# A change to a kernel

A Trainium2 kernel in Tile for eight cores. Each change is traced through the code before it is run; then its result is given, and at the end why.

## The inputs

From the reference program:

~~~python
kernel_name = 'mk_vit_tower_d1_tok_img1024_r4_361add'
~~~

The reference program's inputs, by name, type and shape, before any split over the cores:

~~~text
x: bfloat16 [16, 1, 1024, 256]
L0_tok_W1: bfloat16 [256, 128]
L0_tok_b1: bfloat16 [128]
L0_tok_W2: bfloat16 [128, 1]
L0_tok_b2: bfloat16 [1]
L0_attn_W_k: bfloat16 [256, 256]
L0_attn_W_v: bfloat16 [256, 256]
L0_attn_W_q: bfloat16 [256, 256]
L0_ffn_W1: bfloat16 [8, 1024, 256]
L0_ffn_b1: bfloat16 [8, 1024]
L0_ffn_W2: bfloat16 [8, 256, 1024]
L0_ffn_b2: bfloat16 [8, 256]
~~~

## The kernel

This version passes the check below.

~~~python
import concourse.bass as bass
import concourse.tile as tile
from concourse import mybir
from concourse.libnrt import PhysicalAddress, get_dma_mask_from_physical, logical_to_physical_core_id
from concourse.masks import make_identity
F32 = mybir.dt.float32
BF = mybir.dt.bfloat16
AF = mybir.ActivationFunctionType
OP = mybir.AluOpType
ET = mybir.EngineType
T = 16
D = 256
NH = 16
HW = 1024
def input_shard_spec():
    c = ("core_a", "core_b", "hbm")
    return {
        "x": (None, None, c, None),
        "L0_ffn_W1": (c, None, None),
        "L0_ffn_b1": (c, None),
        "L0_ffn_W2": (c, None, None),
        "L0_ffn_b2": (c, None),
    }
def kernel(tc, ins, outs):
    nc = tc.nc
    x = ins["x"]
    out = outs[0]
    PE, ACT, DVE, POOL = nc.tensor, nc.scalar, nc.vector, nc.gpsimd
    BATCHES = [(0, 3), (3, 6), (6, 9), (9, 11), (11, 12), (12, 13), (13, 14), (14, 15), (15, 16)]
    GROUPS = [(0, 2), (2, 4), (4, 6), (6, 8), (8, 10), (10, 12), (12, 14), (14, 15), (15, 16)]
    from contextlib import ExitStack
    with ExitStack() as es:
        es.enter_context(nc.allow_low_precision(reason="bf16 state and activations"))
        cp = es.enter_context(tc.sbuf_pool(name="const", bufs=1))
        sp = es.enter_context(tc.sbuf_pool(name="state", bufs=2))
        wp = es.enter_context(tc.sbuf_pool(name="work", bufs=2))
        xs = cp.tile([128, T, D], BF, name="xs")
        xv = x[:, 0, :, :].rearrange("t b d -> b t d")
        wn = cp.tile([128, 3, 2, D], BF, name="wn")
        w1 = cp.tile([128, 8, D], BF, name="w1")
        w2 = cp.tile([128, 2, 1024], BF, name="w2")
        b1 = cp.tile([128, 8], BF, name="b1")
        b2 = cp.tile([1, D], BF, name="b2")
        def ldx(eng, i):
            eng.dma_start(out=xs[:, 4 * i:4 * i + 4, :], in_=xv[:, 4 * i:4 * i + 4, :])
        def ldw(eng, i):
            nm = ("L0_attn_W_k", "L0_attn_W_q", "L0_attn_W_v")[i]
            eng.dma_start(out=wn[:, i], in_=ins[nm][:, :].rearrange("(c p) d -> p c d", p=128))
        ident = cp.tile([128, 128], BF, name="ident")
        nident = cp.tile([128, 128], BF, name="nident")
        eps = cp.tile([128, 1], F32, name="eps")
        sel = cp.tile([128, 128], BF, name="sel")
        mhalf = cp.tile([128, 4], F32, name="mhalf")
        scr = cp.tile([128, 1], F32, name="scr")
        wT = cp.tile([128, 2, 3 * D], BF, name="wT")
        xnT = cp.tile([128, 2, T * 128], BF, name="xnT")
        qs = cp.tile([128, T, D], BF, name="qs")
        kn = cp.tile([128, T, D], BF, name="kn")
        mg = cp.tile([128, 3 * D], BF, name="mg")
        mall = cp.tile([128, 8, 3 * D], BF, name="mall")
        ybuf = cp.tile([128, T, D], BF, name="ybuf")
        recv = cp.tile([128, 7, T, D], BF, name="recv")
        hbuf = cp.tile([128, T, D], BF, name="hbuf")
        st = cp.tile([128, T, 6], F32, name="st")
        mv = cp.tile([128, T, 2], F32, name="mv")
        rs = cp.tile([128, T], F32, name="rs")
        ks = cp.tile([128, T, 32], F32, name="ks")
        st2 = cp.tile([128, T, 6], F32, name="st2")
        mv2 = cp.tile([128, T, 2], F32, name="mv2")
        ve2 = cp.tile([128, T], F32, name="ve2")
        rs2 = cp.tile([128, T], F32, name="rs2")
        nb2 = cp.tile([128, T], F32, name="nb2")
        w2T = cp.tile([128, 8, D], BF, name="w2T")
        kb = cp.tile([128, T, D], BF, name="kb")
        kr = cp.tile([128, T, 32], BF, name="kr")
        cs = cp.tile([1, D], F32, name="cs")
        chi = cp.tile([1, D], F32, name="chi")
        clo = cp.tile([1, D], BF, name="clo")
        groups = [list(range(8))]
        es.enter_context(tc.manual_schedule(engines={ET.PE, ET.Activation, ET.DVE, ET.Pool}))
        for i in range(2):
            nc.sync.dma_start(out=xs[:, 2 * i:2 * i + 2, :], in_=xv[:, 2 * i:2 * i + 2, :])
        ldw(nc.scalar, 0)
        ldx(nc.sync, 1)
        ldx(nc.scalar, 2)
        ldw(nc.sync, 2)
        ldx(nc.sync, 3)
        ldw(nc.sync, 1)
        nc.sync.dma_start(out=w2[:], in_=ins["L0_ffn_W2"][0].rearrange("(c p) o -> p c o", p=128))
        nc.sync.dma_start(out=w1[:], in_=ins["L0_ffn_W1"][0].rearrange("(c p) d -> p c d", p=128))
        nc.sync.dma_start(out=b1[:], in_=ins["L0_ffn_b1"][0].rearrange("(c p) -> p c", p=128))
        nc.sync.dma_start(out=b2[:], in_=ins["L0_ffn_b2"][:, :])
        DVE.memset(eps[:], 1e-5)
        ACT.activation(scr[:], eps[:], AF.Sqrt)
        make_identity(nc, ident[:])
        DVE.tensor_scalar(nident[:], ident[:], -1.0, None, OP.mult)
        POOL.memset(sel[:], 0.0)
        POOL.memset(sel[0:2, :], 1.0)
        POOL.memset(mhalf[:], -0.5)
        POOL.memset(mg[:, 2 * D:], 0.0)
        def recipk(b):
            kf = ks[:, 4 * b:4 * b + 4, :].rearrange("p t n -> p (t n)")
            DVE.tensor_scalar(kf, kf, 1e-6, None, OP.add)
            DVE.reciprocal(kr[:, 4 * b:4 * b + 4, :].rearrange("p t n -> p (t n)"), kf)
        def knmul(b):
            DVE.tensor_tensor(
                kn[:, 4 * b:4 * b + 4, :].rearrange("p t (c j n) -> p (t c) j n", c=2, j=8),
                kb[:, 4 * b:4 * b + 4, :].rearrange("p t (c j n) -> p (t c) j n", c=2, j=8),
                kr[:, 4 * b:4 * b + 4, :].rearrange("p t (c n) -> p (t c) n", c=2).unsqueeze(2).broadcast_to([128, 8, 8, NH]),
                OP.mult)
        with tc.psum_pool(name="ps0", bufs=2) as p0:
            def wtrans(m, eng):
                for kc in range(2):
                    pt = p0.tile([128, 2, 2, 128], BF, name="pt")
                    for c in range(2):
                        PE.transpose(pt[:, 0, c, :], wn[:, m, c, kc * 128:(kc + 1) * 128], ident[:])
                    o_ = wT[:, kc, m * D:(m + 1) * D].rearrange("p (c j n) -> p c j n", c=2, j=8)
                    i_ = pt[:, 0].rearrange("p c (n j) -> p c j n", j=8)
                    if eng is ACT:
                        ACT.copy(o_, i_)
                    else:
                        DVE.tensor_copy(o_, i_)
            POOLXN = (3, 5, 7, 9, 11)
            POOLSQ = (1, 2, 3, 4)
            pks = {}
            xns = {}
            sqs = {}
            def d1(u):
                for t in (2 * u, 2 * u + 1):
                    DVE.bn_stats(st[:, t, :], xs[:, t, :])
                for t in (2 * u, 2 * u + 1):
                    DVE.bn_aggr(mv[:, t, :], st[:, t, :])
                ACT.activation(rs[:, 2 * u:2 * u + 2], mv[:, 2 * u:2 * u + 2, 1], AF.Sqrt, bias=eps[:, 0:1])
            def d2(u):
                DVE.reciprocal(rs[:, 2 * u:2 * u + 2], rs[:, 2 * u:2 * u + 2])
                for t in (2 * u, 2 * u + 1):
                    xn = wp.tile([128, D], BF, name="xn", bufs=6)
                    if t in POOLXN:
                        xc = wp.tile([128, D], F32, name="xc")
                        POOL.tensor_tensor(xc[:], xs[:, t, :], mv[:, t, 0:1].broadcast_to([128, D]), OP.subtract)
                        POOL.tensor_tensor(xn[:], xc[:], rs[:, t:t + 1].broadcast_to([128, D]), OP.mult)
                    else:
                        DVE.tensor_scalar(xn[:], xs[:, t, :], mv[:, t, 0:1], rs[:, t:t + 1], OP.subtract, OP.mult)
                    xns[t] = xn
            def x1(u):
                t0 = 2 * u
                pt = p0.tile([128, 2, 2, 128], BF, name="pt")
                for i in range(2):
                    for kc in range(2):
                        PE.transpose(pt[:, i, kc, :], xns[t0 + i][:, kc * 128:(kc + 1) * 128], ident[:])
                ACT.copy(xnT[:, :, t0 * 128:(t0 + 2) * 128].rearrange("p k (i b) -> p i k b", i=2), pt[:])
            def proj(u, m):
                pk = p0.tile([128, 2, D], F32, name="pk", bufs=3)
                for i in range(2):
                    t = 2 * u + i
                    for kc in range(2):
                        PE.matmul(pk[:, i, :], xnT[:, kc, t * 128:(t + 1) * 128], wT[:, kc, m * D:(m + 1) * D], start=kc == 0, stop=kc == 1)
                return pk
            def kcopy(u):
                ACT.copy(kb[:, 2 * u:2 * u + 2, :], pks[u][:])
            def sqr(u):
                sqs[u] = wp.tile([128, 2, D], BF, name="sq", bufs=4)
                kv = kb[:, 2 * u:2 * u + 2, :]
                (POOL if u in POOLSQ else DVE).tensor_tensor(sqs[u][:], kv, kv, OP.mult)
            def knorm(b):
                kp = p0.tile([128, 128], F32, name="kp", bufs=1)
                for i in range(2):
                    sv = sqs[2 * b + i][:].rearrange("p t (c j n) -> p j t c n", c=2, j=8)
                    for j in range(8):
                        PE.matmul(kp[:, i * 64:(i + 1) * 64].rearrange("p (t c n) -> p t c n", t=2, c=2), ident[:], sv[:, j], start=j == 0 and i == 0, stop=j == 7, skip_group_check=True)
                kf = ks[:, 4 * b:4 * b + 4, :].rearrange("p t n -> p (t n)")
                ACT.activation(kf, kp[:], AF.Sqrt)
            def m_trans(u):
                p = p0.tile([128, 2, 2, 128], BF, name="pt")
                for c in range(2):
                    for hc in range(2):
                        PE.transpose(p[:, c, hc, :], w2[:, hc, (2 * u + c) * 128:(2 * u + c + 1) * 128], ident[:])
                DVE.tensor_copy(w2T[:, 2 * u:2 * u + 2, :].rearrange("p c (h o) -> p c h o", h=2), p[:])
            warm = p0.tile([128, 512], F32, name="warm", bufs=1)
            for i in range(24):
                PE.matmul(warm[:, 0:128], ident[:], nident[:], start=True, stop=True, skip_group_check=True)
            d1(0)
            wtrans(0, ACT)
            d1(1)
            for u in range(8):
                d2(u)
                if u + 2 < 8:
                    d1(u + 2)
                x1(u)
                if u >= 1:
                    pks[u - 1] = proj(u - 1, 0)
                if u >= 2:
                    kcopy(u - 2)
                if u >= 3:
                    sqr(u - 3)
                if u == 5:
                    knorm(0)
                    wtrans(2, DVE)
                if u == 7:
                    knorm(1)
            pks[7] = proj(7, 0)
            sqr(5)
            wtrans(1, DVE)
            kcopy(6)
            recipk(0)
            kcopy(7)
            sqr(6)
            knorm(2)
            sqr(7)
            knmul(0)
            m_trans(0)
            knorm(3)
            q0 = proj(0, 1)
            DVE.tensor_copy(qs[:, 0:2, :], q0[:])
            m_trans(1)
            m_trans(2)
            m_trans(3)
        ACT.activation(scr[:], eps[:], AF.Silu)
        p1 = es.enter_context(tc.psum_pool(name="p1", bufs=1))
        S = [None, None]
        Q = {}
        dps = {}
        def bj(ap):
            return ap.rearrange("p (j n) -> p j n", j=8).unsqueeze(2).broadcast_to([128, 8, 8, NH])
        def v4(ap):
            return ap.rearrange("p (j i n) -> p j i n", j=8, i=8)
        def vproj(t):
            for h in range(2):
                d = p1.tile([128, 128], F32, name=f"dps{h}")
                for kc in range(2):
                    PE.matmul(d[:], xnT[:, kc, t * 128:(t + 1) * 128], wT[:, kc, 2 * D + h * 128:2 * D + (h + 1) * 128], start=kc == 0, stop=(kc == 1 and t == 0), skip_group_check=True)
                dps[t, h] = d
        qp = {}
        def qproj(u):
            p = p1.tile([128, 2, D], F32, name="qp")
            for i in range(2):
                t = 2 * u + i
                for kc in range(2):
                    PE.matmul(p[:, i, :], xnT[:, kc, t * 128:(t + 1) * 128], wT[:, kc, D:2 * D], start=kc == 0, stop=kc == 1)
            qp[u] = p
        def qcopy(u):
            ACT.copy(qs[:, 2 * u:2 * u + 2, :], qp[u][:])
        sqp = {}
        sls = {}
        def qred(t, h):
            if h == 0:
                sqp[t] = p1.tile([128, D], F32, name="sqp")
            for j in range(8):
                PE.matmul(sqp[t][:, h * 128:(h + 1) * 128], ident[:], Q[t, h][:, j * 128:(j + 1) * 128], start=(h == 0 and j == 0), stop=j == 7, skip_group_check=True)
        def silu(t):
            sl = wp.tile([128, D], BF, name="sl")
            sc = wp.tile([128, D], BF, name="sc")
            src = sqp[t][:].rearrange("p (c i n) -> p c i n", c=2, i=8)
            ACT.activation(sl[:].rearrange("p (c n i) -> p c i n", c=2, i=8), src, AF.Silu)
            ACT.copy(sc[:].rearrange("p (c n i) -> p c i n", c=2, i=8), src)
            sls[t] = (sl, sc)
        os_ = {}
        def post_o(t):
            os_[t] = wp.tile([128, D], BF, name="o")
            DVE.tensor_tensor(os_[t][:], sls[t][0][:], sls[t][1][:], OP.mult)
        def post_h(t):
            DVE.tensor_tensor(hbuf[:, t, :], os_[t][:], xs[:, t, :], OP.add)
        def post_s(t):
            DVE.bn_stats(st2[:, t, :], hbuf[:, t, :])
        def post_a(t):
            DVE.bn_aggr(mv2[:, t, :], st2[:, t, :])
        def group_of(t):
            for (a, b) in GROUPS:
                if a <= t < b:
                    return a, b
        def post_v(t):
            a, b = group_of(t)
            if t == b - 1:
                DVE.tensor_scalar(ve2[:, a:b], mv2[:, a:b, 1], 1e-5, None, OP.add)
                power(a, b)
        def post_n(t):
            a, b = group_of(t)
            if t == a:
                DVE.scalar_tensor_tensor(nb2[:, a:b], mv2[:, a:b, 0], -1.0, rs2[:, a:b], OP.mult, OP.mult)
        def power(a, b):
            POOL.tensor_tensor(rs2[:, a:b], ve2[:, a:b], mhalf[:, 0:b - a], OP.pow)
        hns = {}
        pts = {}
        hTs = {}
        zs = {}
        def hnorm(t, eng):
            hn = wp.tile([128, D], BF, name="hn")
            if eng is DVE:
                DVE.tensor_scalar(hn[:], hbuf[:, t, :], mv2[:, t, 0:1], rs2[:, t:t + 1], OP.subtract, OP.mult)
            else:
                ACT.activation(hn[:], hbuf[:, t, :], AF.Identity, bias=nb2[:, t:t + 1], scale=rs2[:, t:t + 1])
            hns[t] = hn
        def htrans(t):
            pt = p1.tile([128, 4, 2, 128], BF, name="pt")
            for kc in range(2):
                PE.transpose(pt[:, 0, kc, :], hns[t][:, kc * 128:(kc + 1) * 128], ident[:])
            pts[t] = pt
        def hcopy(t):
            hT = wp.tile([128, 2, 128], BF, name="hT")
            ACT.copy(hT[:], pts[t][:, 0])
            hTs[t] = hT
        def zmm(t):
            g = t // 2
            z = p1.tile([128, 512], F32, name="z")[:, 0:D]
            PE.matmul(z, ident[:], hbuf[:, t, :], start=True, stop=False)
            PE.matmul(z, sel[:], mall[:, g, 2 * D:], start=False, stop=False)
            for kc in range(2):
                PE.matmul(z, hTs[t][:, kc, :], mall[:, g, kc * D:(kc + 1) * D], start=False, stop=kc == 1)
            zs[t] = z
        def ycopy(t):
            ACT.copy(ybuf[:, t, :], zs[t])
        P = {}
        U = {}
        dd = {}
        A = {}
        def mulP(t, h):
            P[h] = wp.tile([128, HW], BF, name=f"P{h}", bufs=1)
            for c in range(2):
                r = slice(c * 512, (c + 1) * 512)
                k = kn[:, t, h * 128 + c * 64:h * 128 + (c + 1) * 64].rearrange("p (j n) -> p j n", j=4).unsqueeze(2).broadcast_to([128, 4, 8, NH])
                DVE.tensor_tensor(P[h][:, r].rearrange("p (j i n) -> p j i n", j=4, i=8), S[h][:, r].rearrange("p (j i n) -> p j i n", j=4, i=8), k, OP.mult)
        def red(t, h):
            for j in range(8):
                PE.matmul(dps[t, h][:], nident[:], P[h][:, j * 128:(j + 1) * 128], start=False, stop=j == 7, skip_group_check=True)
        def delta(t, h):
            dd[h] = wp.tile([128, 128], BF, name=f"d{h}")
            ACT.copy(dd[h][:], dps[t, h][:])
        def mulU(t, h):
            U[h] = wp.tile([128, HW], BF, name=f"U{h}")
            DVE.tensor_tensor(
                v4(U[h][:]), dd[h][:].rearrange("p (i n) -> p i n", i=8).unsqueeze(1).broadcast_to([128, 8, 8, NH]),
                bj(kn[:, t, h * 128:(h + 1) * 128]), OP.mult)
        def addS():
            for c in range(2):
                A[0, c] = p1.tile([128, 512], F32, name=f"A{c}")
                PE.matmul(A[0, c][:], ident[:], S[0][:, c * 512:(c + 1) * 512], start=True, stop=False)
        def addU():
            for c in range(2):
                PE.matmul(A[0, c][:], ident[:], U[0][:, c * 512:(c + 1) * 512], start=False, stop=True)
        def addV():
            A[1] = wp.tile([128, HW], BF, name="A1")
            DVE.tensor_tensor(A[1][:], S[1][:], U[1][:], OP.add)
        def tanh(t, h):
            Sn = sp.tile([128, HW], BF, name=f"S{h}", bufs=3)
            if t == 0:
                ACT.activation(Sn[:], U[h][:], AF.Tanh)
            elif h == 0:
                for c in range(2):
                    ACT.activation(Sn[:, c * 512:(c + 1) * 512], A[0, c][:], AF.Tanh)
            else:
                for c in range(2):
                    ACT.activation(Sn[:, c * 512:(c + 1) * 512], A[1][:, c * 512:(c + 1) * 512], AF.Tanh)
            S[h] = Ss[t, h] = Sn
        Ss = {}
        def mulQ(t, h, eng):
            Q[t, h] = wp.tile([128, HW], BF, name=f"Q{h}", bufs=3)
            eng.tensor_tensor(v4(Q[t, h][:]), v4(Ss[t, h][:]), bj(qs[:, t, h * 128:(h + 1) * 128]), OP.mult)
        def m_mm(hc):
            p = p1.tile([128, 512], F32, name=f"A{hc}")
            for c in range(8):
                PE.matmul(p[:, 0:D], w1[:, c, hc * 128:(hc + 1) * 128], w2T[:, c, :], start=c == 0, stop=c == 7)
            ACT.copy(mg[:, hc * D:(hc + 1) * D], p[:, 0:D])
        pb = {}
        def m_bias():
            pb[0] = p1.tile([128, 512], F32, name="z")
            for c in range(8):
                PE.matmul(pb[0][0:1, 0:D], b1[:, c:c + 1], w2T[:, c, :], start=c == 0, stop=c == 7)
        def m_bias2():
            DVE.tensor_tensor(cs[:], pb[0][0:1, 0:D], b2[:], OP.add)
            DVE.tensor_copy(mg[0:1, 2 * D:], cs[:])
            DVE.tensor_copy(chi[:], mg[0:1, 2 * D:])
            DVE.tensor_tensor(clo[:], cs[:], chi[:], OP.subtract)
            nc.sync.dma_start(out=mg[1:2, 2 * D:], in_=clo[:])
        with tc.collective(replica_groups=groups, shared_outs=[mall[:], recv[:]], sems=1 + len(BATCHES)) as cc:
            def m_send():
                cc.remote_dma_broadcast_einops(mall[:], mg[:], remote_sem=cc.sems[0], repeat="R p f -> S p R f")
                cc.wait_inc(cc.sems[0], 16, acquire=[mall[:]])
            def send(bi):
                t0, t1 = BATCHES[bi]
                sem = cc.sems[1 + bi]
                for arm in tc.SwitchCoreId([ET.Pool, ET.SP], n=256):
                    rank = arm.logical % 8
                    node = arm.node_id_4
                    base = arm.logical - rank
                    phys = [logical_to_physical_core_id(base + r, node) for r in range(8)]
                    if rank != 0:
                        dst = PhysicalAddress.from_phys(phys[0])
                        cc.remote_dma(
                            recv[:, rank - 1, t0:t1, :], ybuf[:, t0:t1, :], remote_sem=sem,
                            pid=dst.pnc, routing_id=dst.rid,
                            dma_engine_mask=get_dma_mask_from_physical(phys[rank], phys[0]))
                    else:
                        inc = sum(bin(get_dma_mask_from_physical(phys[r], phys[0])).count("1") for r in range(1, 8))
                        cc.wait_inc(sem, inc, acquire=[recv[:, :, t0:t1, :]])
                        ov = out[t0:t1].rearrange("t b d -> b t d")
                        nc.sync.dma_start(out=ov[0:128], in_=ybuf[:, t0:t1, :])
                        for t in range(t0, t1):
                            nc.sync.dma_start(out=out[t, 128:].rearrange("(r p) d -> p r d", p=128), in_=recv[:, :, t, :])
            done = [0]
            QDVE = (9,)
            def do_y(u):
                ycopy(u)
                if u == BATCHES[done[0]][1] - 1:
                    send(done[0])
                    done[0] += 1
            vproj(0)
            for t in range(T):
                last = t == T - 1
                hn_t, hc_t, y_t = t - 5, t - 6, t - 6
                if t > 0:
                    mulP(t, 0)
                    red(t, 0)
                if t >= 3:
                    post_a(t - 3)
                if hn_t >= 0:
                    post_n(hn_t)
                if hc_t >= 0:
                    htrans(hc_t)
                if t > 0:
                    mulP(t, 1)
                    red(t, 1)
                    addS()
                if t >= 3:
                    post_v(t - 3)
                if t >= 2:
                    silu(t - 2)
                delta(t, 0)
                if hc_t >= 0:
                    hcopy(hc_t)
                if hn_t >= 0:
                    hnorm(hn_t, ACT)
                if 1 <= t <= 7:
                    qcopy(t)
                delta(t, 1)
                if y_t >= 1:
                    do_y(y_t - 1)
                if t >= 2:
                    post_o(t - 2)
                mulU(t, 0)
                if t >= 2:
                    post_h(t - 2)
                mulU(t, 1)
                if t > 0:
                    addU()
                    addV()
                if t - 1 in QDVE:
                    mulQ(t - 1, 1, DVE)
                if t >= 2:
                    post_s(t - 2)
                if t in (0, 2, 4):
                    recipk(t // 2 + 1)
                if t in (1, 3, 5):
                    knmul(t // 2 + 1)
                tanh(t, 0)
                tanh(t, 1)
                if t == 0:
                    m_mm(0)
                    m_mm(1)
                    m_bias()
                if t == 1:
                    m_bias2()
                mulQ(t, 0, DVE if last else POOL)
                if t not in QDVE:
                    mulQ(t, 1, DVE if last else POOL)
                if hc_t >= 0:
                    zmm(hc_t)
                if t + 1 < T:
                    vproj(t + 1)
                if t <= 6:
                    qproj(t + 1)
                if t == 1:
                    m_send()
                if t >= 1:
                    qred(t - 1, 0)
                    qred(t - 1, 1)
            htrans(10)
            post_a(13)
            post_v(13)
            hnorm(11, DVE)
            silu(14)
            do_y(9)
            hcopy(10)
            zmm(10)
            htrans(11)
            post_o(14)
            post_h(14)
            qred(15, 0)
            qred(15, 1)
            post_s(14)
            do_y(10)
            hcopy(11)
            zmm(11)
            post_a(14)
            silu(15)
            post_v(14)
            hnorm(12, DVE)
            htrans(12)
            post_o(15)
            post_h(15)
            hnorm(13, DVE)
            post_s(15)
            hcopy(12)
            do_y(11)
            post_a(15)
            zmm(12)
            post_v(15)
            htrans(13)
            hnorm(14, DVE)
            hcopy(13)
            do_y(12)
            zmm(13)
            htrans(14)
            hnorm(15, DVE)
            hcopy(14)
            do_y(13)
            zmm(14)
            htrans(15)
            hcopy(15)
            do_y(14)
            zmm(15)
            do_y(15)
~~~

## The check

Each version is built for the chip and then run in the instruction-level simulator with its race detector on. The run must end, and the outputs must be finite and agree with the reference within bounds. A version can fail by a data race, a semaphore race, a deadlock, NaN or inf, wrong values, a read of memory that it has not written, or a refusal by the build. The simulator fills memory that was never written with NaN and refuses most reads of bytes that still belong to an earlier tile. Tile gives a tile its slot at its first write; tiles of one tag take their slots in the order in which the code first writes them, while other ready work may be reordered; a deadlock over slots is found when the kernel is built. The race detector takes semaphore waits and drains, with what follows from them, as order. Queue order serves between TensorE's matmuls and transposes, except in the row-tile case below; on another engine it does not order a compute instruction's write after an earlier compute instruction's read, whatever the distance. It also counts as data races, when nothing orders them, two engines on one PSUM bank and 32-partition quadrant, reads included; two matmuls from different row tiles of one tiling mode into one bank and quadrant; and two Pool instructions in which different Q7 cores both read or both write the same 16 partitions, the cores being counted from each operand's start partition. A wait on an engine's compute instruction covers its earlier compute instructions. Most reads of SBUF or PSUM bytes last written under another tensor's name are refused, padding included.

## Change 1, to the kernel above

~~~diff
--- before.py
+++ after.py
@@ -54,11 +54,17 @@
         scr = cp.tile([128, 1], F32, name="scr")
         wT = cp.tile([128, 2, 3 * D], BF, name="wT")
         xnT = cp.tile([128, 2, T * 128], BF, name="xnT")
+        cdiag = cp.tile([128, 128], BF, name="cdiag")
+        coff = cp.tile([128, 128], BF, name="coff")
+        dg = cp.tile([128, T, 128], BF, name="dg")
+        sd = cp.tile([128, T], F32, name="sd")
+        wr = cp.tile([128, 2, 3 * D], BF, name="wr")
         qs = cp.tile([128, T, D], BF, name="qs")
         kn = cp.tile([128, T, D], BF, name="kn")
         mg = cp.tile([128, 3 * D], BF, name="mg")
         mall = cp.tile([128, 8, 3 * D], BF, name="mall")
         ybuf = cp.tile([128, T, D], BF, name="ybuf")
+        xT = ybuf[:].rearrange("p t d -> p (t d)").rearrange("p (k b) -> p k b", k=2)
         recv = cp.tile([128, 7, T, D], BF, name="recv")
         hbuf = cp.tile([128, T, D], BF, name="hbuf")
         st = cp.tile([128, T, 6], F32, name="st")
@@ -73,16 +79,14 @@
         w2T = cp.tile([128, 8, D], BF, name="w2T")
         kb = cp.tile([128, T, D], BF, name="kb")
         kr = cp.tile([128, T, 32], BF, name="kr")
-        cs = cp.tile([1, D], F32, name="cs")
-        chi = cp.tile([1, D], F32, name="chi")
         clo = cp.tile([1, D], BF, name="clo")
         groups = [list(range(8))]
         es.enter_context(tc.manual_schedule(engines={ET.PE, ET.Activation, ET.DVE, ET.Pool}))
         for i in range(2):
             nc.sync.dma_start(out=xs[:, 2 * i:2 * i + 2, :], in_=xv[:, 2 * i:2 * i + 2, :])
         ldw(nc.scalar, 0)
-        ldx(nc.sync, 1)
-        ldx(nc.scalar, 2)
+        ldx(nc.scalar, 1)
+        ldx(nc.sync, 2)
         ldw(nc.sync, 2)
         ldx(nc.sync, 3)
         ldw(nc.sync, 1)
@@ -94,13 +98,15 @@
         ACT.activation(scr[:], eps[:], AF.Sqrt)
         make_identity(nc, ident[:])
         DVE.tensor_scalar(nident[:], ident[:], -1.0, None, OP.mult)
+        POOL.memset(coff[:], -1.0 / D)
+        DVE.tensor_tensor(cdiag[:], ident[:], coff[:], OP.add)
         POOL.memset(sel[:], 0.0)
         POOL.memset(sel[0:2, :], 1.0)
         POOL.memset(mhalf[:], -0.5)
         POOL.memset(mg[:, 2 * D:], 0.0)
         def recipk(b):
             kf = ks[:, 4 * b:4 * b + 4, :].rearrange("p t n -> p (t n)")
-            DVE.tensor_scalar(kf, kf, 1e-6, None, OP.add)
+            DVE.scalar_tensor_tensor(ks[:, 4 * b:4 * b + 4, :], sd[:, 4 * b:4 * b + 4].unsqueeze(2).broadcast_to([128, 4, 32]), 1e-6, ks[:, 4 * b:4 * b + 4, :], OP.mult, OP.add)
             DVE.reciprocal(kr[:, 4 * b:4 * b + 4, :].rearrange("p t n -> p (t n)"), kf)
         def knmul(b):
             DVE.tensor_tensor(
@@ -108,113 +114,173 @@
                 kb[:, 4 * b:4 * b + 4, :].rearrange("p t (c j n) -> p (t c) j n", c=2, j=8),
                 kr[:, 4 * b:4 * b + 4, :].rearrange("p t (c n) -> p (t c) n", c=2).unsqueeze(2).broadcast_to([128, 8, 8, NH]),
                 OP.mult)
+        def diag(t, eng):
+            if eng is POOL:
+                POOL.tensor_tensor(dg[:, t, :], ident[:], rs[:, t:t + 1].broadcast_to([128, 128]), OP.mult)
+            else:
+                DVE.tensor_scalar(dg[:, t, :], ident[:], rs[:, t:t + 1], None, OP.mult)
+        def strans(u, pt):
+            for i in range(2):
+                t = 2 * u + i
+                for kc in range(2):
+                    PE.matmul(pt[:, i, kc, :], xs[:, t, kc * 128:(kc + 1) * 128], dg[:, t, :], start=(i == 0 and kc == 0), stop=True, skip_group_check=True)
+        def scopy(u, pt, eng):
+            o_ = xnT[:, :, 2 * u * 128:(2 * u + 2) * 128].rearrange("p k (i b) -> p i k b", i=2)
+            (ACT.copy if eng is ACT else DVE.tensor_copy)(o_, pt)
         with tc.psum_pool(name="ps0", bufs=2) as p0:
-            def wtrans(m, eng):
+            POOLSQ = (0, 1, 3, 4, 6)
+            ACTSQ = (2, 5)
+            pks = {}
+            sqs = {}
+            wps = {}
+            def wtr(m):
+                wps[m] = p0.tile([128, 2, 2, 128], BF, name="pt", bufs=3)
                 for kc in range(2):
-                    pt = p0.tile([128, 2, 2, 128], BF, name="pt")
                     for c in range(2):
-                        PE.transpose(pt[:, 0, c, :], wn[:, m, c, kc * 128:(kc + 1) * 128], ident[:])
-                    o_ = wT[:, kc, m * D:(m + 1) * D].rearrange("p (c j n) -> p c j n", c=2, j=8)
-                    i_ = pt[:, 0].rearrange("p c (n j) -> p c j n", j=8)
-                    if eng is ACT:
-                        ACT.copy(o_, i_)
-                    else:
-                        DVE.tensor_copy(o_, i_)
-            POOLXN = (3, 5, 7, 9, 11)
-            POOLSQ = (1, 2, 3, 4)
-            pks = {}
-            xns = {}
-            sqs = {}
-            def d1(u):
+                        PE.transpose(wps[m][:, kc, c, :], wn[:, m, c, kc * 128:(kc + 1) * 128], ident[:])
+            def wcp(m, kc, eng):
+                o_ = wr[:, kc, m * D:(m + 1) * D].rearrange("p (c j n) -> p c j n", c=2, j=8)
+                i_ = wps[m][:, kc].rearrange("p c (n j) -> p c j n", j=8)
+                (ACT.copy if eng is ACT else DVE.tensor_copy)(o_, i_)
+            def wcen(m):
+                p = p0.tile([128, 2, D], F32, name="pk", bufs=4)
+                for kc in range(2):
+                    for k2 in range(2):
+                        PE.matmul(p[:, kc, :], (cdiag if k2 == kc else coff)[:], wr[:, k2, m * D:(m + 1) * D], start=k2 == 0, stop=k2 == 1)
+                ACT.copy(wT[:, :, m * D:(m + 1) * D], p[:])
+            def stats(u):
                 for t in (2 * u, 2 * u + 1):
                     DVE.bn_stats(st[:, t, :], xs[:, t, :])
+            def aggr(u):
                 for t in (2 * u, 2 * u + 1):
                     DVE.bn_aggr(mv[:, t, :], st[:, t, :])
-                ACT.activation(rs[:, 2 * u:2 * u + 2], mv[:, 2 * u:2 * u + 2, 1], AF.Sqrt, bias=eps[:, 0:1])
-            def d2(u):
-                DVE.reciprocal(rs[:, 2 * u:2 * u + 2], rs[:, 2 * u:2 * u + 2])
-                for t in (2 * u, 2 * u + 1):
-                    xn = wp.tile([128, D], BF, name="xn", bufs=6)
-                    if t in POOLXN:
-                        xc = wp.tile([128, D], F32, name="xc")
-                        POOL.tensor_tensor(xc[:], xs[:, t, :], mv[:, t, 0:1].broadcast_to([128, D]), OP.subtract)
-                        POOL.tensor_tensor(xn[:], xc[:], rs[:, t:t + 1].broadcast_to([128, D]), OP.mult)
-                    else:
-                        DVE.tensor_scalar(xn[:], xs[:, t, :], mv[:, t, 0:1], rs[:, t:t + 1], OP.subtract, OP.mult)
-                    xns[t] = xn
-            def x1(u):
-                t0 = 2 * u
-                pt = p0.tile([128, 2, 2, 128], BF, name="pt")
+            def stdv(b):
+                ACT.activation(sd[:, 4 * b:4 * b + 4], mv[:, 4 * b:4 * b + 4, 1], AF.Sqrt, bias=eps[:, 0:1])
+            pts0 = {}
+            def xtr(u):
+                pts0[u] = p0.tile([128, 2, 2, 128], BF, name="pt", bufs=3)
                 for i in range(2):
                     for kc in range(2):
-                        PE.transpose(pt[:, i, kc, :], xns[t0 + i][:, kc * 128:(kc + 1) * 128], ident[:])
-                ACT.copy(xnT[:, :, t0 * 128:(t0 + 2) * 128].rearrange("p k (i b) -> p i k b", i=2), pt[:])
-            def proj(u, m):
-                pk = p0.tile([128, 2, D], F32, name="pk", bufs=3)
+                        PE.transpose(pts0[u][:, i, kc, :], xs[:, 2 * u + i, kc * 128:(kc + 1) * 128], ident[:])
+            def xcp(u, eng):
+                o_ = xT[:, :, 2 * u * 128:(2 * u + 2) * 128].rearrange("p k (i b) -> p i k b", i=2)
+                (ACT.copy if eng is ACT else DVE.tensor_copy)(o_, pts0[u][:])
+            def kproj(u):
+                pk = p0.tile([128, 2, D], F32, name="pk", bufs=4)
                 for i in range(2):
                     t = 2 * u + i
                     for kc in range(2):
-                        PE.matmul(pk[:, i, :], xnT[:, kc, t * 128:(t + 1) * 128], wT[:, kc, m * D:(m + 1) * D], start=kc == 0, stop=kc == 1)
-                return pk
+                        PE.matmul(pk[:, i, :], xT[:, kc, t * 128:(t + 1) * 128], wT[:, kc, 0:D], start=kc == 0, stop=kc == 1)
+                pks[u] = pk
             def kcopy(u):
                 ACT.copy(kb[:, 2 * u:2 * u + 2, :], pks[u][:])
-            def sqr(u):
                 sqs[u] = wp.tile([128, 2, D], BF, name="sq", bufs=4)
                 kv = kb[:, 2 * u:2 * u + 2, :]
-                (POOL if u in POOLSQ else DVE).tensor_tensor(sqs[u][:], kv, kv, OP.mult)
-            def knorm(b):
+                if u in ACTSQ:
+                    ACT.activation(sqs[u][:], pks[u][:], AF.Square)
+                else:
+                    (POOL if u in POOLSQ else DVE).tensor_tensor(sqs[u][:], kv, kv, OP.mult)
+            kps = {}
+            def kred(b):
                 kp = p0.tile([128, 128], F32, name="kp", bufs=1)
                 for i in range(2):
                     sv = sqs[2 * b + i][:].rearrange("p t (c j n) -> p j t c n", c=2, j=8)
                     for j in range(8):
                         PE.matmul(kp[:, i * 64:(i + 1) * 64].rearrange("p (t c n) -> p t c n", t=2, c=2), ident[:], sv[:, j], start=j == 0 and i == 0, stop=j == 7, skip_group_check=True)
-                kf = ks[:, 4 * b:4 * b + 4, :].rearrange("p t n -> p (t n)")
-                ACT.activation(kf, kp[:], AF.Sqrt)
-            def m_trans(u):
-                p = p0.tile([128, 2, 2, 128], BF, name="pt")
-                for c in range(2):
-                    for hc in range(2):
-                        PE.transpose(p[:, c, hc, :], w2[:, hc, (2 * u + c) * 128:(2 * u + c + 1) * 128], ident[:])
-                DVE.tensor_copy(w2T[:, 2 * u:2 * u + 2, :].rearrange("p c (h o) -> p c h o", h=2), p[:])
-            warm = p0.tile([128, 512], F32, name="warm", bufs=1)
-            for i in range(24):
-                PE.matmul(warm[:, 0:128], ident[:], nident[:], start=True, stop=True, skip_group_check=True)
-            d1(0)
-            wtrans(0, ACT)
-            d1(1)
-            for u in range(8):
-                d2(u)
-                if u + 2 < 8:
-                    d1(u + 2)
-                x1(u)
-                if u >= 1:
-                    pks[u - 1] = proj(u - 1, 0)
-                if u >= 2:
-                    kcopy(u - 2)
-                if u >= 3:
-                    sqr(u - 3)
-                if u == 5:
-                    knorm(0)
-                    wtrans(2, DVE)
-                if u == 7:
-                    knorm(1)
-            pks[7] = proj(7, 0)
-            sqr(5)
-            wtrans(1, DVE)
+                kps[b] = kp
+            def ksqrt(b):
+                ACT.activation(ks[:, 4 * b:4 * b + 4, :].rearrange("p t n -> p (t n)"), kps[b][:], AF.Sqrt)
+            warm = p0.tile([128, 512], F32, name="kp", bufs=1)
+            def fill(n):
+                for i in range(n):
+                    PE.matmul(warm[:, 0:128], ident[:], nident[:], start=True, stop=True, skip_group_check=True)
+            fill(14)
+            xtr(0)
+            stats(0)
+            xcp(0, DVE)
+            wtr(0)
+            wcp(0, 0, ACT)
+            wcp(0, 1, DVE)
+            xtr(1)
+            fill(2)
+            xcp(1, DVE)
+            wcen(0)
+            aggr(0)
+            stats(1)
+            xtr(2)
+            kproj(0)
+            kcopy(0)
+            xcp(2, DVE)
+            aggr(1)
+            xtr(3)
+            kproj(1)
+            kcopy(1)
+            xcp(3, DVE)
+            stdv(0)
+            stats(2)
+            xtr(4)
+            kproj(2)
+            kcopy(2)
+            xcp(4, DVE)
+            wtr(2)
+            stats(3)
+            xtr(5)
+            kproj(3)
+            kcopy(3)
+            wcp(2, 0, ACT)
+            wcp(2, 1, ACT)
+            xcp(5, DVE)
+            aggr(2)
+            aggr(3)
+            xtr(6)
+            kproj(4)
+            kcopy(4)
+            stdv(1)
+            wcen(2)
+            xcp(6, DVE)
+            stats(4)
+            xtr(7)
+            kproj(5)
+            kcopy(5)
+            kred(0)
+            wtr(1)
+            xcp(7, DVE)
+            stats(5)
+            ksqrt(0)
+            kproj(6)
             kcopy(6)
+            aggr(4)
+            aggr(5)
+            kproj(7)
+            kcopy(7)
+            kred(1)
+            ksqrt(1)
+            stdv(2)
+            stats(6)
+            stats(7)
+            aggr(6)
+            aggr(7)
+            wcp(1, 0, ACT)
+            wcp(1, 1, ACT)
+            kred(2)
+            ksqrt(2)
+            wcen(1)
+            kred(3)
+            ksqrt(3)
+            stdv(3)
             recipk(0)
-            kcopy(7)
-            sqr(6)
-            knorm(2)
-            sqr(7)
+            DVE.reciprocal(rs[:, 0:8], sd[:, 0:8])
+            diag(0, DVE)
+            diag(1, DVE)
+            pt = p0.tile([128, 2, D], F32, name="pk", bufs=4)[:].rearrange("p i (k b) -> p i k b", k=2)
+            strans(0, pt)
+            scopy(0, pt, DVE)
             knmul(0)
-            m_trans(0)
-            knorm(3)
-            q0 = proj(0, 1)
-            DVE.tensor_copy(qs[:, 0:2, :], q0[:])
-            m_trans(1)
-            m_trans(2)
-            m_trans(3)
+            for t in range(2, 8):
+                diag(t, POOL)
+            DVE.reciprocal(rs[:, 8:16], sd[:, 8:16])
+            for t in range(8, 12):
+                diag(t, POOL)
         ACT.activation(scr[:], eps[:], AF.Silu)
         p1 = es.enter_context(tc.psum_pool(name="p1", bufs=1))
         S = [None, None]
@@ -355,21 +421,33 @@
         def mulQ(t, h, eng):
             Q[t, h] = wp.tile([128, HW], BF, name=f"Q{h}", bufs=3)
             eng.tensor_tensor(v4(Q[t, h][:]), v4(Ss[t, h][:]), bj(qs[:, t, h * 128:(h + 1) * 128]), OP.mult)
-        def m_mm(hc):
-            p = p1.tile([128, 512], F32, name=f"A{hc}")
+        mp = {}
+        def m_trans(u):
+            p = p1.tile([128, 512], BF, name="z")[:].rearrange("p (c h i) -> p c h i", c=2, h=2)
+            for c in range(2):
+                for hc in range(2):
+                    PE.transpose(p[:, c, hc, :], w2[:, hc, (2 * u + c) * 128:(2 * u + c + 1) * 128], ident[:])
+            mp[u] = p
+        def m_tcopy(u):
+            ACT.copy(w2T[:, 2 * u:2 * u + 2, :].rearrange("p c (h o) -> p c h o", h=2), mp[u])
+        def m_mm(hc, half):
+            if half == 0:
+                mp["m"] = p1.tile([128, 512], F32, name="z")
+            for c in range(4 * half, 4 * half + 4):
+                PE.matmul(mp["m"][:, 0:D], w1[:, c, hc * 128:(hc + 1) * 128], w2T[:, c, :], start=c == 0, stop=c == 7)
+        def m_copy(hc):
+            ACT.copy(mg[:, hc * D:(hc + 1) * D], mp["m"][:, 0:D])
+        def m_bias():
+            mp["b"] = p1.tile([128, 512], F32, name="z")
             for c in range(8):
-                PE.matmul(p[:, 0:D], w1[:, c, hc * 128:(hc + 1) * 128], w2T[:, c, :], start=c == 0, stop=c == 7)
-            ACT.copy(mg[:, hc * D:(hc + 1) * D], p[:, 0:D])
-        pb = {}
-        def m_bias():
-            pb[0] = p1.tile([128, 512], F32, name="z")
-            for c in range(8):
-                PE.matmul(pb[0][0:1, 0:D], b1[:, c:c + 1], w2T[:, c, :], start=c == 0, stop=c == 7)
-        def m_bias2():
-            DVE.tensor_tensor(cs[:], pb[0][0:1, 0:D], b2[:], OP.add)
-            DVE.tensor_copy(mg[0:1, 2 * D:], cs[:])
-            DVE.tensor_copy(chi[:], mg[0:1, 2 * D:])
-            DVE.tensor_tensor(clo[:], cs[:], chi[:], OP.subtract)
+                PE.matmul(mp["b"][0:1, 0:D], b1[:, c:c + 1], w2T[:, c, :], start=c == 0, stop=False)
+            PE.matmul(mp["b"][0:1, 0:D], ident[0:1, 0:1], b2[:], start=False, stop=True)
+        def m_bhi():
+            ACT.copy(mg[0:1, 2 * D:], mp["b"][0:1, 0:D])
+        def m_blo():
+            PE.matmul(mp["b"][0:1, 0:D], nident[0:1, 0:1], mg[0:1, 2 * D:], start=False, stop=True, skip_group_check=True)
+        def m_blc():
+            ACT.copy(clo[:], mp["b"][0:1, 0:D])
             nc.sync.dma_start(out=mg[1:2, 2 * D:], in_=clo[:])
         with tc.collective(replica_groups=groups, shared_outs=[mall[:], recv[:]], sems=1 + len(BATCHES)) as cc:
             def m_send():
@@ -403,7 +481,31 @@
                 if u == BATCHES[done[0]][1] - 1:
                     send(done[0])
                     done[0] += 1
+            def m_all(f, *a):
+                return lambda: f(*a)
+            def pair(u):
+                p = p1.tile([128, 2, D], F32, name="qp")[:].rearrange("p i (k b) -> p i k b", k=2)
+                strans(u, p)
+                scopy(u, p, ACT)
+            EARLY_ACT = {
+                1: [m_all(m_tcopy, 1)],
+                2: [m_all(m_tcopy, 2)],
+                3: [m_all(m_tcopy, 3)],
+                4: [m_all(m_copy, 0)],
+                5: [m_all(m_copy, 1)],
+                6: [m_all(m_bhi), m_all(m_blo), m_all(m_blc)],
+            }
+            EARLY_PE = {
+                0: [m_all(m_trans, 0), m_all(m_tcopy, 0), m_all(m_trans, 1)],
+                1: [m_all(m_trans, 2)],
+                2: [m_all(m_trans, 3)],
+                3: [m_all(m_mm, 0, 0), m_all(m_mm, 0, 1)],
+                4: [m_all(m_mm, 1, 0), m_all(m_mm, 1, 1)],
+                5: [m_all(m_bias)],
+            }
             vproj(0)
+            qproj(0)
+            qcopy(0)
             for t in range(T):
                 last = t == T - 1
                 hn_t, hc_t, y_t = t - 5, t - 6, t - 6
@@ -431,6 +533,9 @@
                     hnorm(hn_t, ACT)
                 if 1 <= t <= 7:
                     qcopy(t)
+                if t in EARLY_ACT:
+                    for f in EARLY_ACT[t]:
+                        f()
                 delta(t, 1)
                 if y_t >= 1:
                     do_y(y_t - 1)
@@ -453,12 +558,13 @@
                     knmul(t // 2 + 1)
                 tanh(t, 0)
                 tanh(t, 1)
-                if t == 0:
-                    m_mm(0)
-                    m_mm(1)
-                    m_bias()
+                if t <= 6:
+                    pair(t + 1)
+                for f in EARLY_PE.get(t, ()):
+                    f()
                 if t == 1:
-                    m_bias2()
+                    for t_ in range(12, 16):
+                        diag(t_, POOL)
                 mulQ(t, 0, DVE if last else POOL)
                 if t not in QDVE:
                     mulQ(t, 1, DVE if last else POOL)
@@ -468,7 +574,7 @@
                     vproj(t + 1)
                 if t <= 6:
                     qproj(t + 1)
-                if t == 1:
+                if t == 6:
                     m_send()
                 if t >= 1:
                     qred(t - 1, 0)
~~~

### Trace

1. The hunks in order.
 - New SBUF tiles `cdiag`, `coff`, `dg`, `sd`, `wr`; `xT` is a view of `ybuf`; `cs` and `chi` go; two x loads change queue.
 - `coff` is filled with -1/256 and `cdiag` with `ident + coff`. `recipk` now adds `sd*1e-6`. `diag`, `strans`, `scopy` are added.
 - The first phase is rewritten on PSUM tags `pt` (3), `pk` (4), `kp` (1), with `warm` under tag `kp`.
 - The FFN merge (`m_trans`, `m_mm`, `m_bias`, `m_bhi/blo/blc`) moves into the loop on tag `z`.
 - `pair` on tag `qp`, the `EARLY_*` tables, and `qproj(0)`/`qcopy(0)` before the loop are added; `diag` 12-15 run at t=1.
 - `m_send()` moves from t=1 to t=6.

2. Space. Kept const tiles with `clo`: 153216 bytes per partition, small ones padded to 32. New tiles: 256+256+4096+64+3072 = 7744, giving 160960. State: 2*3*2048 = 12288. Work: `sq` 4096, `sl/sc/o/hn/hT` 5120, `P` 4096, `d` 1024, `U` 8192, `A1` 4096, `Q` 12288 = 38912. The total is 212160, under the limit of about 208 KiB. Net growth is 7744 - 7168 (`cs`, `chi`, `xn`, `xc`) = 576. PSUM: 3+4+1 banks first, then `dps0`, `dps1`, `qp`, `sqp`, `pt`, `z`, `A0`, `A1`. Eight each time; it fits.

3. Arithmetic. Is the mean still removed? `wcen` multiplies `wr` by I - 1/256 over both 128-row halves, `cdiag` where `k2 == kc` and `coff` otherwise, so the projections centre x through the weights. The raw k lacks 1/sd. Dividing by (norm + 1e-6*sd) equals the old normalised k over (norm + 1e-6). `strans` gives x[b,d]*rs[b] transposed, so v and q carry the scale. The values agree.

4. Zero regions in `strans`. Only i=0, kc=0 has start. Per the Trainium skill's PSUM page, that clears the written bits of the whole bank over the quadrants; the three other 128-column blocks find clear bits and overwrite. `m_blo` uses start=False on the bias bank and adds -mg to the fp32 bias, leaving the low part. Both hold.

5. Slots of `pt`: xtr0, wtr0, xtr1, xtr2, xtr3, xtr4, wtr2, xtr5, xtr6, xtr7, wtr1. xtr2 needs `xcp(0)`, xtr3 needs both `wcp(0,..)`, xtr7 needs `wcp(2,..)`; each stands earlier on its engine. `wcp(0,0,ACT)` and `wcp(0,1,DVE)` read one bank. Is that a collision? They access one tile, and Tile orders accesses of two engines to one bank of a tensor. Closed.

6. Slots of `sq` (4) and `kp`. `sq` 4 waits for `kred(0)`, which needs `sq` 0 and 1 from Pool, both earlier. `sq` 6 and 7 wait for `kred(1)`, whose inputs 2 (ACT) and 3 (Pool) precede; on PE, `kproj(6)` and `kproj(7)` depend only on copies already queued. `kred(b+1)` follows `ksqrt(b)` in the code. `warm` is last written by `fill(2)`, before `kred(0)`. No cycle.

7. Statistics. `stdv(0)` follows `aggr(0)` and `aggr(1)`; `stdv(3)` follows `aggr(7)`. `rs[:,0:8]` and `rs[:,8:16]` are written before the `diag` calls that read them. `diag` 12-15 come at t=1, and `pair(6)`, which needs t=12,13, at t=5.

8. Tag `qp` in the loop. Before it: `qproj(0)`, `qcopy(0)`. t=0: `pair(1)` waits for `qcopy(0)`, `scopy` frees it, and `qproj(1)` reads `xnT` 2,3. t=1: `qcopy(1)`, then `pair(2)`. t=6: `pair(7)`, `qproj(7)`; t=7: `qcopy(7)`. `vproj(2)` at t=1 reads columns that `pair(1)` wrote at t=0. In order.

9. Tag `z`: `m_trans(0)` and its copy at t=0, then transposes 1-3 with copies at t=1..3; `m_mm(0)` at t=3 with its copy at t=4; `m_mm(1)` at t=4 with its copy at t=5; bias at t=5; `m_bhi`, `m_blo`, `m_blc` at t=6. The next user is `zmm(0)`, after `m_blc` at t=6. No slot cycle. `xT` shares `ybuf` under its own name: the last read is `kproj(7)`, the first overwrite `ycopy(0)` at t=7.

10. Who writes `mall` before its first read? The reader is `zmm`: `PE.matmul(z, sel[:], mall[:, g, 2 * D:], ...)`, called by `if hc_t >= 0: zmm(hc_t)` with `hc_t = t - 6`. At t=0..5 it is skipped. At t=6 `hc_t` is 0, so `zmm(0)` reads `mall[:, 0, 512:768]` and then `mall[:, 0, 0:512]`. The only writer is the broadcast in `m_send`, with its `cc.wait_inc(cc.sems[0], 16, acquire=[mall[:]])`.

11. Where is `m_send` relative to that? In the t=6 body the order is `zmm(hc_t)`, `vproj(t + 1)`, `qproj(t + 1)`, then `if t == 6: m_send()`. The writer is traced after the first reader. Formerly it ran at t=1, five trips ahead. Could anything else fill the bytes? No memset or DMA writes `mall`. Could a peer's broadcast arrive first? Every core runs the same code, and each core's broadcast follows its own `zmm(0)` in the traced order, its write of `mall` coming after that read as a dependency. `zmm(0)` has no wait on `cc.sems[0]`, so no acquire covers it. Only from t=7, with `zmm(1)`, does the acquire precede.

12. What follows. `zmm(0)` on the TensorEngine reads `mall` rows never written, so NaN fill is met by the read itself. A peer's broadcast that overlaps a slower core's `zmm(0)` would also be an unordered remote write against a read.

13. Weighing. Space, slots, arithmetic and PSUM order close. The fault is `zmm(0)` ahead of `m_send`, present on every core. The unwritten read comes before the possible race, so the forecast is a read of memory never written.

Verdict before the run: it reads memory that it has not written, or goes out of bounds (chance of passing: 4 in 100).

### Result

The version read memory that it had not written, or went out of bounds.

~~~text
concourse.bass_interp.WorkerFailure: Worker process crashed during simulation: 1 (exit code 1), 2 (exit code 1), 3 (exit code 1), 4 (exit code 1), 5 (exit code 1), 6 (exit code 1), 7 (exit code 1), 8 (exit code 1)
Worker 1 raised RuntimeError: Attempt to read data for sbuf tensor mall_125 (id: 28) accessed memory that's uninitialized
(The other workers' errors are in this exception's `raised`, and on stderr.)
~~~

## Trying a fix

Step 11 found this fault: the message names `mall_125` in SBUF as uninitialized, on workers 1 to 8, and `zmm(0)` at t=6 precedes `m_send()` in the code. The repair must place the broadcast and its acquire after `m_blc` and before `zmm(0)`.

~~~diff
--- before.py
+++ after.py
@@ -569,4 +569,6 @@
                 if t not in QDVE:
                     mulQ(t, 1, DVE if last else POOL)
+                if t == 6:
+                    m_send()
                 if hc_t >= 0:
                     zmm(hc_t)
@@ -575,6 +577,4 @@
                 if t <= 6:
                     qproj(t + 1)
-                if t == 6:
-                    m_send()
                 if t >= 1:
                     qred(t - 1, 0)
~~~

`zmm(0)` now follows the acquire, so its reads of `mall` wait for 16. The send reads only `mg`, whose last parts come from `m_blc` and its DMA earlier at t=6; no core's send depends on its own `zmm(0)`, so no cycle arises. Space is unchanged. The remaining risk is a fault beyond t=6 that the early stop hid, such as `ybuf` reused after `xT`, or values; both traced clean. Chance of passing: 87 in 100.

The patched version passed the check.

The run confirms that an acquire declared ahead of `zmm(0)` closes the fault, and that no second fault stood behind it in this check; the patched version was not run on a chip. It is a cure. `zmm(0)` waits for the broadcast in the same trip, with `vproj(7)` and `qproj(7)` behind it on TensorE. One sentence before the patch says too much: the printed message gives the error on `mall_125` for worker 1 alone, and of workers 2 to 8 it shows only that they crashed. That the fault is on every core follows from the code, which all cores run up to `zmm(0)`. Directly after the t=6 `EARLY_ACT` calls is another place (not run).

## Why change 1 failed

`cc.wait_inc` with `acquire=`, as this kernel calls it, executes nothing. Of the reads and writes of the named buffer, it makes only this core's later ones wait for the count, so a reader ahead of it in the code is left uncovered. The rule comes from the tools' semantics of `wait_inc`. Before the change, `m_send` at t=1 protected this reader. On a chip the matmul would multiply stale SBUF, or bytes a peer was just writing, so token 0 could be wrong (not run).

The trace in hindsight. Steps 10 and 11 decided it, and they hold. Step 11 leaves its question about a peer's earlier broadcast to step 12, which names a possible remote write against an unordered read. The patched version does not have that second fault: each receiver's `zmm(0)` now waits for all the senders' counts. The result settles the doubt over unwritten bytes; the race was not reported.

To carry over. When a change moves a collective send later in an unrolled loop, compare its place within the trip with the first read of the received buffer: `wait_inc` with `acquire=` protects only the reads and writes that follow it in the code.
